# A change to a kernel

A Trainium2 kernel in raw Bass for eight cores. Each change is traced through the code before it is run; then its result is given, and at the end why.

## The inputs

From the reference program:

~~~python
kernel_name = 'mk_seq_preln_d1_jaxref_1024_be196f'
def setup_inputs(seed: int = 0):
    np.random.seed(seed)
    _w = jnp.asarray
    def _L0_attn_setup():
        import jax, jax.numpy as jnp
        import numpy as np
        B, T, E = (2, 2048, 1024)
        H, DH = (16, 64)
        DKV = 256
        DR = 32
        def _rope(x):
            d = x.shape[-1]
            t = x.shape[-2]
            half = d // 2
            inv = 1.0 / 10000.0 ** (jnp.arange(half, dtype=jnp.float32) / half)
            ang = jnp.arange(t, dtype=jnp.float32)[:, None] * inv[None, :]
            cos, sin = (jnp.cos(ang), jnp.sin(ang))
            x1, x2 = (x[..., :half], x[..., half:])
            return jnp.concatenate([x1 * cos - x2 * sin, x2 * cos + x1 * sin], axis=-1)
        key = jax.random.key(seed)
        ks = jax.random.split(key, 9)
        s = 0.02
        return {'x': jax.random.normal(ks[0], (B, T, E), dtype=jnp.float32), 'Wq': jax.random.normal(ks[1], (E, H * DH), dtype=jnp.float32) * s, 'Wqr': jax.random.normal(ks[2], (E, H * DR), dtype=jnp.float32) * s, 'Wkr': jax.random.normal(ks[3], (E, DR), dtype=jnp.float32) * s, 'Wkvd': jax.random.normal(ks[4], (E, DKV), dtype=jnp.float32) * s, 'Wku': jax.random.normal(ks[5], (DKV, H * DH), dtype=jnp.float32) * s, 'Wvu': jax.random.normal(ks[6], (DKV, H * DH), dtype=jnp.float32) * s, 'Wo': jax.random.normal(ks[7], (E, E), dtype=jnp.float32) * s, 'lobo_log': jnp.zeros((H,), dtype=jnp.float32)}
    _L0_attn_in = _L0_attn_setup()
    def _L0_ffn_setup():
        import jax, jax.numpy as jnp
        import numpy as np
        HIDDEN = 1024
        INNER = 4096
        def _weight_quant(w):
            scale = 1.0 / jnp.clip(jnp.mean(jnp.abs(w)), 1e-05)
            wq = jnp.clip(jnp.round(w * scale), -1.0, 1.0) / scale
            return w + jax.lax.stop_gradient(wq - w)
        def _act_quant(x):
            scale = 127.0 / jnp.clip(jnp.max(jnp.abs(x), axis=-1, keepdims=True), 1e-05)
            xq = jnp.clip(jnp.round(x * scale), -128.0, 127.0) / scale
            return x + jax.lax.stop_gradient(xq - x)
        def _bitlinear(x, w):
            return jnp.einsum('bsi,oi->bso', _act_quant(x), _weight_quant(w))
        key = jax.random.key(seed)
        k0, k1, k2, k3 = jax.random.split(key, 4)
        x = jax.random.normal(k0, (4, 2048, HIDDEN), dtype=jnp.float32)
        w_gate = jax.random.normal(k1, (INNER, HIDDEN), dtype=jnp.float32) / np.sqrt(HIDDEN)
        w_up = jax.random.normal(k2, (INNER, HIDDEN), dtype=jnp.float32) / np.sqrt(HIDDEN)
        w_down = jax.random.normal(k3, (HIDDEN, INNER), dtype=jnp.float32) / np.sqrt(INNER)
        return {'x': x, 'w_gate': w_gate, 'w_up': w_up, 'w_down': w_down}
    _L0_ffn_in = _L0_ffn_setup()
    _d = {
        "L0_attn_x": _L0_attn_in["x"],
        "L0_attn_Wq": _L0_attn_in["Wq"],
        "L0_attn_Wqr": _L0_attn_in["Wqr"],
        "L0_attn_Wkr": _L0_attn_in["Wkr"],
        "L0_attn_Wkvd": _L0_attn_in["Wkvd"],
        "L0_attn_Wku": _L0_attn_in["Wku"],
        "L0_attn_Wvu": _L0_attn_in["Wvu"],
        "L0_attn_Wo": _L0_attn_in["Wo"],
        "L0_attn_lobo_log": _L0_attn_in["lobo_log"],
        "L0_ffn_w_gate": _L0_ffn_in["w_gate"],
        "L0_ffn_w_up": _L0_ffn_in["w_up"],
        "L0_ffn_w_down": _L0_ffn_in["w_down"],
    }
    _x0 = _d["L0_attn_x"]
    _d["L0_attn_x"] = jax.random.normal(jax.random.fold_in(jax.random.key(seed), 1), (16, 2048, 1024), dtype=_x0.dtype)
    del _x0
    return _d
~~~

## The kernel

This version passes the check below. Parts that the changes do not touch are left out, as marked.

~~~python
import math
from contextlib import ExitStack
import numpy as np
import ml_dtypes
import concourse.bass as bass
import concourse.mybir as mybir
from concourse.bass_utils import run_bass_kernel_spmd
# ... lines 8 to 13 stand in the diff
NCORE = 8
SEQ = 2
T = 2048
E = 1024
H, DH, DR, DKV = 16, 64, 32, 256
INNER = 4096
NST = 16
NTILE = SEQ * NST
NPAIR = H // 2
# ... lines 23 to 25 left out
MAGIC = 1.5 * 2.0 ** 23
def host_constants():
# ... lines 28 to 35 left out
    ang = np.arange(T, dtype=np.float64)[None, :] * inv[:, None]
    cos = np.concatenate([np.cos(ang), np.cos(ang)], axis=0)
    sin = np.concatenate([-np.sin(ang), np.sin(ang)], axis=0)
    c["c_tabq"] = np.concatenate(
        [np.full((DH, T), SCALE), cos * SCALE, sin * SCALE],
        axis=0).astype(np.float32)
    c["c_tabk"] = np.concatenate(
        [np.tile(cos, (4, 1)), np.tile(sin, (4, 1))],
        axis=1).astype(np.float32)
    return c
def build_program():
# ... lines 47 to 50 left out
    def din(name, shape, dtype):
        d[name] = nc.dram_tensor(name, shape, dtype, kind="ExternalInput").ap()
    def dscr(name, shape, dtype):
        return nc.dram_tensor(name, shape, dtype, kind="Internal").ap()
# ... lines 55 to 62 left out
    din("wgT", [E, INNER], F32)
    din("wuT", [E, INNER], F32)
    din("wdT", [INNER, E], F32)
# ... lines 66 to 68 left out
    din("c_tabq", [128, T], F32)
    din("c_tabk", [128, 2 * T], F32)
    out_d = nc.dram_tensor("out", [SEQ, T, E], F32, kind="ExternalOutput").ap()
    attnT_scr = dscr("attnT_scr", [SEQ, NPAIR, 128, T], BF16)
    w8_scr = dscr("w8_scr", [3, 128, 32768], FP8)
    wo_scr = dscr("wo_scr", [128, 8 * E], BF16)
    def sb(name, shape, dtype, scope=ctx):
        return scope.enter_context(nc.sbuf_tensor(name, shape, dtype))
    def pst(name, shape, dtype, scope=ctx):
        return scope.enter_context(nc.psum_tensor(name, shape, dtype))
    def sem(name):
        return ctx.enter_context(nc.semaphore(name))
    def sems(name, n):
        return [sem("%s%d" % (name, b)) for b in range(n)]
    def need(eng, s, n):
        if n > 0:
            eng.wait_ge(s, n)
    class Own:
        def __init__(self, name):
            self.s = sem(name)
            self.n = 0
        def count(self, inst):
            self.n += 1
            return inst.then_inc(self.s, 1)
        def settle(self, eng):
            if self.n:
                eng.wait_ge(self.s, self.n)
    vown = Own("vector_done")
    gown = Own("gpsimd_done")
    c_ident = sb("sb_c_ident", [128, 128], BF16)
    c_mask = sb("sb_c_mask", [128, 128], BF16)
    c_onesf = sb("sb_c_onesf", [128, 128], F32)
# ... lines 101 to 107 stand in the diff
    const_in = sem("const_in")
    lobo_exp = sem("lobo_exp")
    with nc.Block() as blk:
        @blk.sync
        def _(sync):
            for name, buf in (("c_ident", c_ident), ("c_mask", c_mask),
                              ("c_onesf", c_onesf), ("lobo4", lb4)):
                sync.dma_start(out=buf[:], in_=d[name]).then_inc(const_in, 16)
            sync.wait_ge(const_in, 16 * 4)
        @blk.scalar
        def _(scalar):
            scalar.wait_ge(const_in, 16 * 4)
            scalar.activation(out=c4[:], in_=lb4[:],
                              func=AF.Exp).then_inc(lobo_exp, 1)
        @blk.vector
        def _(vector):
            vown.count(vector.memset(epsc[:], EPS))
    att = ExitStack()
    hT = sb("hT", [128, 8 * T], BF16, att)
    V = sb("V", [128, NST * E], BF16, att)
    latT = sb("latT", [128, 2 * T], BF16, att)
# ... lines 129 to 132 left out
    wq32 = sb("wq32", [128, 8 * 256], F32, att)
    wqb = [sb("wqb%d" % b, [128, 8 * 256], BF16, att) for b in range(2)]
    QT = [[sb("QT%d%d" % (b, h), [128, T], BF16, att) for h in range(2)]
          for b in range(2)]
    KT = [[sb("KT%d%d" % (b, h), [128, T], BF16, att) for h in range(2)]
          for b in range(2)]
    tabq = sb("tabq", [128, T], F32, att)
    S = pst("S", [128, 4096], F32, att)
    hT3 = hT[:].rearrange("p (k t) -> p k t", k=8)
    latT3 = latT[:].rearrange("p (k t) -> p k t", k=2)
    a_x_in, a_st, a_std, a_h = (sems("a_x_in", 3), sem("a_stats"),
                                sem("a_std"), sem("a_h"))
    a_hT = sems("a_hT", 2)
    a_w_in, a_w = sems("a_w_in", 6), sem("a_w_bf16")
    a_wo_in, a_wo, a_wo_out = sems("a_wo_in", 2), sem("a_wo"), sems(
        "a_wo_out", 2)
    a_tab, a_kr_out = sem("a_tab_in"), sem("a_kr_out")
    a_lat_ps, a_lat = sem("a_lat_ps"), sem("a_lat")
    a_kr_ps, a_kr, a_krd = sem("a_kr_ps"), sem("a_kr_read"), sem("a_kr_done")
    a_v_ps, a_v = sem("a_v_ps"), sem("a_v")
    q_ps, q_ev = sem("q_ps"), sem("q_evicted")
    k_ps, k_ev = sem("k_ps"), sem("k_evicted")
    wq_in, wq_bf = sem("wq_in"), sem("wq_bf16")
    w_row, w_sum, w_mean = sem("w_row"), sem("w_sum"), sem("w_mean")
    def q_matmuls(tensor, ps, P, hd, c):
        for k in range(8):
            a = 256 * k + 128 * hd
            mm = tensor.matmul(
# ... lines 161 to 164 left out
    def k_matmuls(tensor, ps, p, hd, c):
        for k in range(2):
            a = E * k + 64 * (2 * p + hd)
            mm = tensor.matmul(
# ... lines 169 to 172 left out
    def q_evict(vector, ps, P, hd, c):
        vector.tensor_tensor(QT[P % 2][hd][:, 512 * c:512 * (c + 1)],
                             ps[:, 0:512], tabq[:, 512 * c:512 * (c + 1)],
                             ALU.mult).then_inc(q_ev, 1)
# ... lines 177 to 179 left out
    def load_wq(sync, P):
        p = P % NPAIR
        sync.dma_start(
            out=wq32[:].rearrange("p (k n) -> p k n", k=8),
            in_=d["wqp"].rearrange("(k p) n -> p k n", p=128)[
                :, :, 256 * p:256 * (p + 1)]).then_inc(wq_in, 16)
    def stage_prologue(s):
        sc = ExitStack()
# ... lines 188 to 202 left out
        with nc.Block() as blk:
            @blk.sync
            def _(sync):
# ... lines 206 to 227 left out
                for i in range(NST):
# ... lines 229 to 236 left out
                    if i == 4:
                        sync.wait_ge(wq_bf, P0 + 1)
# ... lines 239 to 256 left out
            def _(gpsimd):
                if s == 0:
                    for b, (src, dst) in enumerate(
# ... lines 260 to 262 left out
                        gpsimd.tensor_copy(out=dst[:],
                                           in_=src[:]).then_inc(a_w, 1)
                for x in range(2):
                    gpsimd.wait_ge(wq_in, 16 * (P0 + x + 1))
                    gpsimd.tensor_copy(out=wqb[x][:],
                                       in_=wq32[:]).then_inc(wq_bf, 1)
# ... lines 269 to 276 left out
            def _(vector):
# ... lines 278 to 292 left out
                def hidden(i):
# ... lines 294 to 299 left out
                    vector.tensor_scalar(
                        out=hb[i % 2][:], in0=xb[i % 3][:],
                        scalar1=mv[:, 2 * i:2 * i + 1],
                        scalar2=rs[:, i:i + 1], op0=ALU.subtract,
                        op1=ALU.mult).then_inc(a_h, 1)
                def rope(c):
# ... lines 306 to 309 left out
                    vown.count(vector.tensor_tensor(
                        kra[64:128, :], S[64:128, 1024:1536],
                        tabk[64:128, 512 * c:512 * (c + 1)], ALU.mult))
                    vector.tensor_tensor(
                        krb[64:128, :], S[64:128, 1536:2048],
                        tabk[64:128, T + 512 * c:T + 512 * (c + 1)],
                        ALU.mult).then_inc(a_kr, 1)
                    vown.settle(vector)
                    vector.wait_ge(a_kr, g + 1)
                    vector.tensor_tensor(
                        KT[0][0][64:128, 512 * c:512 * (c + 1)],
                        kra[64:128, :], krb[64:128, :],
                        ALU.add).then_inc(a_krd, 1)
                    vector.wait_ge(a_krd, g + 1)
                    for b, h in ((0, 1), (1, 0), (1, 1)):
                        vown.count(vector.tensor_copy(
# ... lines 326 to 328 left out
                for i in range(1, NST):
# ... lines 330 to 332 left out
                        rope(i // 4 - 2)
                hidden(NST - 1)
                for c in (2, 3):
                    rope(c)
                if s == 0:
                    vector.wait_ge(a_tab, 16)
                for m in range(8):
                    c, hd = divmod(m, 2)
# ... lines 341 to 351 stand in the diff
                        scalar1=1.0 / (INNER * E), scalar2=EPS, op0=ALU.mult,
                        op1=ALU.max))
                    vown.settle(vector)
                    vector.reciprocal(sw[:, 0:3], mw[:, 0:3]).then_inc(
                        w_mean, 1)
            @blk.scalar
            def _(scalar):
                def roots(c):
                    for i in range(4 * c, 4 * c + 4):
                        scalar.wait_ge(a_st, NST * s + i + 1)
# ... lines 362 to 365 left out
                def evict(c):
                    g = 4 * s + c
                    scalar.wait_ge(a_lat_ps, g + 1)
                    scalar.copy(
                        out=latT3[:, :, 512 * c:512 * (c + 1)],
                        in_=S[:, 0:1024].rearrange("p (k t) -> p k t", k=2)
                    ).then_inc(a_lat, 1)
                    for i in range(4 * c, 4 * c + 4):
                        scalar.wait_ge(a_v_ps, NST * s + i + 1)
                        scalar.copy(out=V[:, E * i:E * (i + 1)],
                                    in_=S[:, 2048:3072]).then_inc(a_v, 1)
# ... lines 377 to 386 left out
                for m in range(8):
                    c, hd = divmod(m, 2)
# ... lines 389 to 391 left out
            def _(tensor):
                for c in range(4):
# ... lines 394 to 399 left out
                    for m in range(2):
                        for k in range(8):
                            mm = tensor.matmul(
# ... lines 403 to 408 left out
                    mm.then_inc(a_lat_ps, 1)
                    need(tensor, a_kr, g)
                    for m in range(2):
                        for k in range(8):
                            mm = tensor.matmul(
# ... lines 414 to 417 left out
                                rhs=hT[:, T * k + 512 * c:
                                       T * k + 512 * (c + 1)],
                                start=(k == 0), stop=(k == 7))
                    mm.then_inc(a_kr_ps, 1)
                    tensor.wait_ge(a_lat, g + 1)
                    for i in range(4 * c, 4 * c + 4):
                        need(tensor, a_v, NST * s + i)
                        for k in range(2):
                            for n in range(2):
                                mm = tensor.matmul(
                                    out=S[:, 2048 + 512 * n:
                                          2048 + 512 * (n + 1)],
                                    lhsT=latT[:, T * k + 128 * i:
                                              T * k + 128 * i + 128],
# ... lines 432 to 434 left out
                        mm.then_inc(a_v_ps, 1)
                tensor.wait_ge(wq_bf, P0 + 1)
                for m in range(8):
                    c, hd = divmod(m, 2)
                    need(tensor, k_ev, 8 * P0 + m)
                    k_matmuls(tensor, S[:, 3072:3584], 0, hd,
                              c).then_inc(k_ps, 1)
                    need(tensor, q_ev, 8 * P0 + m)
                    q_matmuls(tensor, S[:, 3584:4096], P0, hd, c).then_inc(
                        q_ps, 1)
                if s == 1:
                    tensor.wait_ge(w_row, 3)
                    tensor.matmul(out=S[:, 0:3], lhsT=c_onesf[:],
                                  rhs=prow[:, 0:3], start=True,
                                  stop=True).then_inc(w_sum, 1)
        sc.close()
    NG = 64
    class Unit:
        pass
# ... lines 454 to 461 stand in the diff
            if Gl < NG:
# ... lines 463 to 469 stand in the diff
                    npiece += 1
                    u.pieces.append((ring, col, min(1024, u.ki - col),
                                     hold[ring], npiece))
                    hold[ring] = (("exp", npiece),)
# ... lines 474 to 488 stand in the diff
    pv_ps = sem("pv_ps")
# ... lines 490 to 591 stand in the diff
                    for b in range(3):
                        sync.wait_ge(t_out[b], 16 * 32)
            @blk.tensor
            def _(tensor):
                def hold_for(waits):
                    for name, n in waits:
                        tensor.wait_ge(released[name], n)
                def scores(u):
                    q = QT[u.P % 2][u.hd]
                    kt = KT[u.P % 2][u.hd]
                    for slot, col, w, waits, k in u.pieces:
                        hold_for(waits)
                        o = 1024 * slot
                        for b in range(0, w, 512):
                            ww = min(512, w - b)
                            end = col + b + ww == u.ki
                            mm = tensor.matmul(
                                out=S[:, o + b:o + b + ww],
                                lhsT=q[:, 128 * u.i:128 * u.i + 128],
                                rhs=kt[:, col + b:col + b + ww],
                                start=True, stop=not end)
                        if end:
                            mm = tensor.matmul(
                                out=S[:, o + w - 128:o + w], lhsT=c_ident[:],
                                rhs=c_mask[:], start=False, stop=True)
# ... lines 617 to 634 stand in the diff
                        for part, src in enumerate((hi, lo)):
                            mm = tensor.matmul(
                                out=S[:, o + 128 * r:o + 128 * r + 128],
                                lhsT=src[Gl % 2][:, 128 * r:128 * r + 128],
# ... lines 639 to 645 stand in the diff
                            u = unit(Gl, n4)
                            if u.n == 0:
# ... lines 648 to 654 stand in the diff
                            slot, waits = kq_slot[m]
                            tensor.wait_ge(wq_bf, P + 1)
                            hold_for(waits)
                            o = 1024 * slot
                            k_matmuls(tensor, S[:, o:o + 512], P % NPAIR, hd,
# ... lines 660 to 746 stand in the diff
                            u = unit(Gl, n4)
                            U = 32 * u.P + u.n
                            scalar.wait_ge(s_nm, U + 1)
# ... lines 750 to 803 stand in the diff
                        h3 = hi[b][:].rearrange("p (u c) -> p u c", u=4)
                        l3 = lo[b][:].rearrange("p (u c) -> p u c", u=4)
                        gown.count(gpsimd.tensor_copy(out=h3, in_=rb))
# ... lines 807 to 832 stand in the diff
        stage_attention(s)
    att.close()
    ffn = ExitStack()
    f_w_in, f_wo_in = sems("f_w_in", 12), sem("f_wo_in")
    f_at_in, f_x_in = sems("f_at_in", 2), sems("f_x_in", 2)
    f_o_ps, f_x2, f_h2 = sem("f_o_ps"), sem("f_x2"), sem("f_h2")
    f_xq, f_xqT = sem("f_xq"), sems("f_xqT", 2)
    f_g_ps, f_u_ps, f_d_ps = sem("f_g_ps"), sem("f_u_ps"), sem("f_d_ps")
    f_gate, f_gup, f_q, f_gT = (sem("f_gate"), sem("f_gup"), sem("f_gupq"),
                                sem("f_gT"))
    f_o, f_out = sem("f_o"), sems("f_out", 2)
    f_var, f_std = sem("f_var"), sem("f_std")
# ... lines 845 to 869 left out
    with nc.Block() as blk:
# ... lines 871 to 932 left out
        def _(tensor):
            def project(t):
                tensor.wait_ge(f_at_in[t % 2], 16 * (t // 2 + 1))
                need(tensor, f_x2, t)
                for k in range(8):
                    for n in range(2):
                        mm = tensor.matmul(
# ... lines 940 to 943 left out
                mm.then_inc(f_o_ps, 1)
            tensor.wait_ge(f_wo_in, 16)
            project(0)
            for t in range(NTILE + 1):
                if t < NTILE:
                    tensor.wait_ge(f_xqT[t % 2], 16 * (t // 2 + 1))
                    for Q in range(4):
                        u = 4 * t + Q
                        for x, ps, wsb, free, done in (
# ... lines 953 to 957 left out
                            for k in range(8):
                                for n in range(2):
                                    a = INNER * k + 1024 * Q + 512 * n
                                    mm = tensor.matmul(
# ... lines 962 to 966 left out
                            mm.then_inc(done, 1)
                        if Q == 1 and t + 1 < NTILE:
                            project(t + 1)
                if t > 0:
# ... lines 971 to 975 left out
                    for k in range(32):
                        for n in range(2):
                            a = E * k + 512 * n
                            mm = tensor.matmul(
# ... lines 980 to 983 left out
                    mm.then_inc(f_d_ps, 1)
# ... lines 985 to 1003 left out
        def _(vector):
            def hidden(t):
# ... lines 1006 to 1008 left out
                vector.tensor_tensor(x2t[:], psO[:], xb[t % 2][:],
                                     ALU.add).then_inc(f_x2, 1)
# ... lines 1011 to 1048 left out
                vector.tensor_scalar(
                    out=xq[:], in0=h2[:], scalar1=MAGIC, scalar2=None,
                    op0=ALU.subtract).then_inc(f_xq, 1)
            def product(t, Q):
# ... lines 1053 to 1057 left out
                vector.tensor_tensor(gup[:, q4], psU[:], gates[u % 2][:],
                                     ALU.mult).then_inc(f_gup, 1)
# ... lines 1060 to 1063 left out
            def rounding(t):
# ... lines 1065 to 1082 left out
                for Q in range(4):
# ... lines 1084 to 1088 left out
                    vector.tensor_scalar(
                        out=gupq[:, q4], in0=gup[:, q4], scalar1=MAGIC,
                        scalar2=None, op0=ALU.subtract).then_inc(f_q, 1)
            def output(t):
# ... lines 1093 to 1095 left out
                vector.scalar_tensor_tensor(
                    out=osb[t % 2][:], in0=psD[:], scalar=fd[:, t:t + 1],
                    in1=x2[t % 3][:], op0=ALU.mult, op1=ALU.add).then_inc(
# ... lines 1099 to 1150 left out
~~~

## The check

Each version is built for the chip and then run in the instruction-level simulator with its race detector on. The run must end, and the outputs must be finite and agree with the reference within bounds. A version can fail by a data race, a semaphore race, a deadlock, NaN or inf, wrong values, a read of memory that it has not written, or a refusal by the build. The simulator fills memory that was never written with NaN and refuses most reads of bytes that still belong to an earlier tile.

## Change 1, to the kernel above

~~~diff
--- before.py
+++ after.py
@@ -8,6 +8,7 @@
 F32 = mybir.dt.float32
 BF16 = mybir.dt.bfloat16
 FP8 = mybir.dt.float8e4
+U32 = mybir.dt.uint32
 AF = mybir.ActivationFunctionType
 ALU = mybir.AluOpType
 AX = mybir.AxisListType
@@ -101,7 +102,6 @@
     c4 = sb("c4", [128, 32], F32)
     lb4 = sb("lb4", [128, 32], F32)
     epsc = sb("epsc", [128, 1], F32)
-    accb = sb("accb", [128, 48], F32)
     prow = sb("prow", [128, 4], F32)
     mw = sb("mw", [128, 4], F32)
     sw = sb("sw", [128, 4], F32)
@@ -341,11 +341,6 @@
                     vector.wait_ge(q_ps, 8 * P0 + m + 1)
                     q_evict(vector, S[:, 3584:4096], P0, hd, c)
                 if s == 1:
-                    for wi in range(3):
-                        vector.tensor_reduce(
-                            out=prow[:, wi:wi + 1],
-                            in_=accb[:, 16 * wi:16 * wi + 16], axis=AX.X,
-                            op=ALU.add).then_inc(w_row, 1)
                     vector.wait_ge(w_sum, 1)
                     vown.count(vector.tensor_scalar(
                         out=mw[:, 0:3], in0=S[:, 0:3],
@@ -454,8 +449,8 @@
     units, kq_slot, pv_slot = [], {}, {}
     ring = 0
     npiece = 0
-    for Gg in range(SEQ * NG + SEQ):
-        sq, Gl = divmod(Gg, NG + 1)
+    for Gg in range(SEQ * (NG + 2)):
+        sq, Gl = divmod(Gg, NG + 2)
         if Gl == 0:
             hold = [(), (), (), ()]
         for n4 in range(4):
@@ -463,7 +458,8 @@
                 u = Unit()
                 u.P = NPAIR * sq + Gl // 8
                 u.n = 4 * (Gl % 8) + n4
-                u.i, u.hd = u.n // 2, u.n % 2
+                u.hd, u.r = n4 // 2, 1 - n4 % 2
+                u.i = 15 - Gl % 8 if u.r else Gl % 8
                 u.ki = 128 * (u.i + 1)
                 u.pieces = []
                 for col in range(0, u.ki, 1024):
@@ -474,15 +470,15 @@
                     ring = (ring + 1) % 4
                 u.last = npiece
                 units.append(u)
-            if n4 == 1 and Gl < NG - 8:
+            if n4 == 1 and Gl >= 2:
+                g = NG * sq + Gl - 2
+                pv_slot[g] = (ring, hold[ring])
+                hold[ring] = (("at", g + 1),)
+                ring = (ring + 1) % 4
+            if n4 == 3 and Gl < NG - 8:
                 m = 8 * (NPAIR * sq + Gl // 8 + 1) + Gl % 8
                 kq_slot[m] = (ring, hold[ring])
                 hold[ring] = (("q", m + 1), ("k", m + 1))
-                ring = (ring + 1) % 4
-            if n4 == 3 and Gl >= 1:
-                g = NG * sq + Gl - 1
-                pv_slot[g] = (ring, hold[ring])
-                hold[ring] = (("at", g + 1),)
                 ring = (ring + 1) % 4
     s_ps, s_nm, s_exp = sem("scores_ps"), sem("s_negmax"), sem("s_exp")
     p_T = sems("p_transposed", 4)
@@ -490,102 +486,91 @@
     d_sum, d_rec, d_hl = sem("den_sum"), sem("den_rec"), sem("den_hilo")
     r_ps, r_sb = sem("r_ps"), sem("r_sb")
     at_sb, at_out = sem("at_sb"), sems("at_out", 2)
-    w_in, w_abs = sems("w_abs_in", 2), sem("w_abs")
+    w_in, w_pos, w_abs = sems("w_abs_in", 4), sem("w_pos"), sem("w_abs")
     t_in, t_c, t_q, t_out = (sems("t_in", 4), sem("t_c"), sem("t_q"),
                              sems("t_out", 3))
     released = {"exp": s_exp, "q": q_ev, "k": k_ev, "at": at_sb}
     def weight_piece(c):
-        wi, k = divmod(c, 16)
-        w3 = d[("wgT", "wuT", "wdT")[wi]].rearrange("(k p) n -> p k n", p=128)
-        if wi == 2:
-            return w3[:, 2 * k:2 * k + 2, :]
-        return w3[:, k // 2:k // 2 + 1, 2048 * (k % 2):2048 * (k % 2 + 1)]
-    def ternary_count(Gl):
-        return (0, 1, 1, 1, 2, 2, 2, 3)[Gl % 8] if Gl < NG else 0
+        wi, a = divmod(c, 32)
+        w = d[("wgT", "wuT", "wdT")[wi]]
+        k, off = divmod(1024 * a, w.shape[1])
+        return w.rearrange("(k p) n -> p k n", p=128)[:, k, off:off + 1024]
+    def pieces_of(Gl):
+        a = 3 * (Gl // 2) + Gl % 2
+        return range(a, a + 1 + Gl % 2) if 0 <= Gl < NG else range(0)
     def stage_attention(s):
         sc = ExitStack()
-        Pb = [sb("P%d_%d" % (s, b), [128, T], BF16, sc) for b in range(4)]
-        PT = [[sb("PT%d_%d%d" % (s, b, h), [128, NST * 256], BF16, sc)
+        Pb = [sb("P%d_%d" % (s, b), [128, 1024 if b % 2 else T], BF16, sc)
+              for b in range(4)]
+        PT = [[sb("PT%d_%d%d" % (s, b, h), [128, 24 * 128], BF16, sc)
                for h in range(2)] for b in range(2)]
-        PT4 = [[PT[b][h][:].rearrange("p (r j q) -> p r j q", r=2, q=128)
-                for h in range(2)] for b in range(2)]
         nm = sb("nm%d" % s, [128, 8], F32, sc)
         nmt = sb("nmt%d" % s, [128, 4], F32, sc)
-        den = [sb("den%d_%d" % (s, b), [128, 8], F32, sc) for b in range(2)]
+        den = [sb("den%d_%d" % (s, b), [128, 6], F32, sc) for b in range(2)]
         dsum = [sb("dsum%d_%d" % (s, b), [128, 4], F32, sc) for b in range(2)]
         rec = [sb("rec%d_%d" % (s, b), [128, 4], F32, sc) for b in range(2)]
         hi = [sb("hi%d_%d" % (s, b), [128, 256], BF16, sc) for b in range(2)]
         lo = [sb("lo%d_%d" % (s, b), [128, 256], BF16, sc) for b in range(2)]
         Rs = sb("Rs%d" % s, [128, 256], F32, sc)
         atb = [sb("atb%d_%d" % (s, b), [128, 256], BF16, sc) for b in range(2)]
+        wr = [sb("wr%d_%d" % (s, b), [128, 1024], F32, sc) for b in range(4)]
         if s == 0:
-            wst = [sb("wst%d" % b, [128, 2048], F32, sc) for b in range(2)]
+            acc = sb("wacc", [128, 1024], F32, sc)
         else:
-            wr = [sb("wr%d" % b, [128, 1024], F32, sc) for b in range(4)]
             w8 = [sb("w8o%d" % b, [128, 1024], FP8, sc) for b in range(3)]
         def unit(Gl, n4):
             return units[32 * NPAIR * s + 4 * Gl + n4]
         with nc.Block() as blk:
             @blk.sync
             def _(sync):
-                stat = 0
-                tl = ts = 0
+                def load_weights(Gl):
+                    for c in pieces_of(Gl):
+                        if s == 0:
+                            need(sync, w_abs, c - 3)
+                        else:
+                            need(sync, t_q, c - 3)
+                        sync.dma_start(
+                            out=wr[c % 4][:], in_=weight_piece(c)).then_inc(
+                                (w_in if s == 0 else t_in)[c % 4], 16)
+                load_weights(0)
                 for Gl in range(NG + 2):
                     Gg = NG * s + Gl
                     for n4 in range(4):
                         if Gl < NG:
                             u = unit(Gl, n4)
                             sync.wait_ge(s_exp, u.last)
-                            if n4 < 2:
+                            if n4 == 0:
                                 need(sync, pv_ps, Gg - 1)
-                            r = n4 // 2
+                            o = 1024 * u.r
                             sync.dma_start_transpose(
-                                out=PT4[Gl % 2][u.hd][:, r, 0:u.i + 1, :],
+                                out=PT[Gl % 2][u.hd][:, o:o + u.ki].rearrange(
+                                    "p (j q) -> p j q", q=128),
                                 in_=Pb[n4][:, 0:u.ki]).then_inc(p_T[n4], 16)
                         if n4 == 0 and Gl % 8 == 1 and Gl < NG - 16:
                             P = NPAIR * s + Gl // 8 + 2
                             sync.wait_ge(wq_bf, P)
                             load_wq(sync, P)
-                        if n4 == 1 and Gl >= 2:
+                        if n4 == 2 and Gl >= 2:
                             p, g = divmod(Gl - 2, 8)
                             sync.wait_ge(at_sb, Gg - 1)
                             sync.dma_start(
-                                out=attnT_scr[s, p, :,
-                                              256 * g:256 * (g + 1)],
-                                in_=atb[Gl % 2][:]).then_inc(
-                                    at_out[Gl % 2], 16)
-                        if s == 0 and n4 == 3 and Gl < NG and Gl % 8 >= 2:
-                            need(sync, w_abs, stat - 1)
-                            sync.dma_start(
-                                out=wst[stat % 2][:].rearrange(
-                                    "p (k n) -> p k n",
-                                    k=(2 if stat >= 32 else 1)),
-                                in_=weight_piece(stat)).then_inc(
-                                    w_in[stat % 2], 16)
-                            stat += 1
-                        if s == 1 and n4 == 0:
-                            for x in range(ternary_count(Gl)):
-                                wi, a = divmod(tl, 32)
-                                src = d[("wgT", "wuT", "wdT")[wi]]
-                                k0, off = divmod(1024 * a, src.shape[1])
-                                need(sync, t_q, tl - 3)
-                                sync.dma_start(
-                                    out=wr[tl % 4][:],
-                                    in_=src.rearrange(
-                                        "(k p) n -> p k n", p=128)[
-                                            :, k0, off:off + 1024]).then_inc(
-                                                t_in[tl % 4], 16)
-                                tl += 1
-                        if s == 1 and n4 == 3 and Gl >= 1:
-                            for x in range(ternary_count(Gl - 1)):
-                                wi, a = divmod(ts, 32)
-                                sync.wait_ge(t_q, ts + 1)
+                                out=attnT_scr[s, p].rearrange(
+                                    "p (i q) -> p i q", q=128)[
+                                        :, g:16 - g:15 - 2 * g, :],
+                                in_=atb[Gl % 2][:].rearrange(
+                                    "p (r q) -> p r q", r=2)).then_inc(
+                                        at_out[Gl % 2], 16)
+                        if n4 == 2:
+                            load_weights(Gl + 1)
+                        if s == 1 and n4 == 3:
+                            for c in pieces_of(Gl - 1):
+                                wi, a = divmod(c, 32)
+                                sync.wait_ge(t_q, c + 1)
                                 sync.dma_start(
                                     out=w8_scr[wi, :, 1024 * a:
                                                1024 * (a + 1)],
-                                    in_=w8[ts % 3][:]).then_inc(
-                                        t_out[ts % 3], 16)
-                                ts += 1
+                                    in_=w8[c % 3][:]).then_inc(
+                                        t_out[c % 3], 16)
                 for b in range(2):
                     sync.wait_ge(at_out[b], 16 * (NG // 2) * (s + 1))
                 if s == 1:
@@ -617,18 +602,28 @@
                         mm.then_inc(s_ps, 1)
                 def pv(Gl, o):
                     p, g = divmod(Gl, 8)
-                    J = 2 * g + 2
-                    for j in range(J):
-                        r0 = 1 if j == J - 1 else 0
+                    for j in range(16 - g):
                         for hd in range(2):
                             a = E * j + 64 * (2 * p + hd)
-                            mm = tensor.matmul(
-                                out=S[64 * hd:64 * hd + 64,
-                                      o + 128 * r0:o + 256].rearrange(
-                                          "p (r q) -> p r q", q=128),
-                                lhsT=V[:, a:a + 64],
-                                rhs=PT4[Gl % 2][hd][:, r0:2, j, :],
-                                start=(j == 0), stop=(j == J - 1))
+                            pt = PT[Gl % 2][hd]
+                            if j <= g:
+                                mm = tensor.matmul(
+                                    out=S[64 * hd:64 * hd + 64,
+                                          o:o + 256].rearrange(
+                                              "p (r q) -> p r q", q=128),
+                                    lhsT=V[:, a:a + 64],
+                                    rhs=pt[:, 0:2048].rearrange(
+                                        "p (r j q) -> p r j q", r=2,
+                                        q=128)[:, :, j, :],
+                                    start=(j == 0), stop=False)
+                            else:
+                                mm = tensor.matmul(
+                                    out=S[64 * hd:64 * hd + 64,
+                                          o + 128:o + 256],
+                                    lhsT=V[:, a:a + 64],
+                                    rhs=pt[:, 1024 + 128 * j:
+                                           1152 + 128 * j],
+                                    start=False, stop=(j == 15 - g))
                     mm.then_inc(pv_ps, 1)
                 def reciprocals(Gl, o):
                     for r in range(2):
@@ -639,7 +634,7 @@
                                 rhs=c_ident[:], start=(part == 0),
                                 stop=(part == 1))
                     mm.then_inc(r_ps, 1)
-                for Gl in range(NG + 1):
+                for Gl in range(NG + 2):
                     Gg = NG * s + Gl
                     for n4 in range(4):
                         if Gl < NG:
@@ -648,7 +643,15 @@
                                 tensor.wait_ge(q_ev, 8 * (u.P + 1))
                                 tensor.wait_ge(k_ev, 8 * (u.P + 1))
                             scores(u)
-                        if n4 == 1 and Gl < NG - 8:
+                        if n4 == 1 and Gl >= 2:
+                            slot, waits = pv_slot[Gg - 2]
+                            hold_for(waits)
+                            tensor.wait_ge(d_hl, Gg - 1)
+                            reciprocals(Gl - 2, 1024 * slot + 512)
+                            for b in range(4):
+                                tensor.wait_ge(p_T[b], 16 * (Gg - 1))
+                            pv(Gl - 2, 1024 * slot)
+                        if n4 == 3 and Gl < NG - 8:
                             P = NPAIR * s + Gl // 8 + 1
                             m = 8 * P + Gl % 8
                             c, hd = divmod(Gl % 8, 2)
@@ -660,87 +663,94 @@
                                       c).then_inc(k_ps, 1)
                             q_matmuls(tensor, S[:, o + 512:o + 1024], P, hd,
                                       c).then_inc(q_ps, 1)
-                        if n4 == 3 and Gl >= 1:
-                            slot, waits = pv_slot[Gg - 1]
-                            for b in range(4):
-                                tensor.wait_ge(p_T[b], 16 * Gg)
-                            hold_for(waits)
-                            pv(Gl - 1, 1024 * slot)
-                            tensor.wait_ge(d_hl, Gg)
-                            reciprocals(Gl - 1, 1024 * slot + 512)
             @blk.vector
             def _(vector):
-                tq = 0
+                def maximum(u):
+                    U = 32 * u.P + u.n
+                    col = nm[:, U % 8:U % 8 + 1]
+                    if len(u.pieces) == 1:
+                        o = 1024 * u.pieces[0][0]
+                        vector.wait_ge(s_ps, u.last)
+                        vector.tensor_reduce(
+                            out=col, in_=S[:, o:o + u.ki], axis=AX.X,
+                            op=ALU.max, negate=True).then_inc(s_nm, 1)
+                        return
+                    h = 2 * u.hd
+                    need(vector, s_nm, U - 1)
+                    for x, (slot, c0, w, waits, k) in enumerate(u.pieces):
+                        o = 1024 * slot
+                        vector.wait_ge(s_ps, k)
+                        vown.count(vector.tensor_reduce(
+                            out=nmt[:, h + x:h + x + 1], in_=S[:, o:o + w],
+                            axis=AX.X, op=ALU.max, negate=True))
+                    vown.settle(vector)
+                    vector.tensor_tensor(col, nmt[:, h:h + 1],
+                                         nmt[:, h + 1:h + 2],
+                                         ALU.min).then_inc(s_nm, 1)
+                def magnitude(c):
+                    w = wr[c % 4][:].bitcast(U32)
+                    vector.wait_ge(w_in[c % 4], 16 * (c // 4 + 1))
+                    vector.tensor_scalar(
+                        out=w, in0=w, scalar1=0x7fffffff, scalar2=None,
+                        op0=ALU.bitwise_and).then_inc(w_pos, 1)
+                def ternary(c):
+                    vector.wait_ge(t_c, c + 1)
+                    need(vector, t_out[c % 3], 16 * (c // 3))
+                    vector.tensor_scalar(
+                        out=w8[c % 3][:], in0=wr[c % 4][:], scalar1=-1.0,
+                        scalar2=None, op0=ALU.max,
+                        saturate=False).then_inc(t_q, 1)
                 for Gl in range(NG + 2):
                     Gg = NG * s + Gl
                     for n4 in range(4):
                         if Gl < NG:
-                            u = unit(Gl, n4)
-                            U = 32 * u.P + u.n
-                            col = nm[:, U % 8:U % 8 + 1]
-                            if len(u.pieces) == 1:
-                                o = 1024 * u.pieces[0][0]
-                                vector.wait_ge(s_ps, u.last)
-                                vector.tensor_reduce(
-                                    out=col, in_=S[:, o:o + u.ki], axis=AX.X,
-                                    op=ALU.max, negate=True).then_inc(s_nm, 1)
-                            else:
-                                h = 2 * (U % 2)
-                                need(vector, s_nm, U - 1)
-                                for x, (slot, c0, w, waits, k) in enumerate(
-                                        u.pieces):
-                                    o = 1024 * slot
-                                    vector.wait_ge(s_ps, k)
-                                    vown.count(vector.tensor_reduce(
-                                        out=nmt[:, h + x:h + x + 1],
-                                        in_=S[:, o:o + w],
-                                        axis=AX.X, op=ALU.max, negate=True))
-                                vown.settle(vector)
-                                vector.tensor_tensor(
-                                    col, nmt[:, h:h + 1],
-                                    nmt[:, h + 1:h + 2],
-                                    ALU.min).then_inc(s_nm, 1)
-                        if n4 == 0 and Gl >= 2:
+                            maximum(unit(Gl, n4))
+                        if n4 == 1 and Gl >= 2:
                             b = Gl % 2
                             o = 1024 * pv_slot[Gg - 2][0]
                             vector.wait_ge(r_sb, Gg - 1)
+                            vector.wait_ge(pv_ps, Gg - 1)
                             need(vector, at_out[b], 16 * ((Gg - 2) // 2))
                             vector.tensor_tensor(
                                 atb[b][:], S[:, o:o + 256], Rs[:],
                                 ALU.mult).then_inc(at_sb, 1)
-                        if n4 == 1 and Gl < NG - 8:
+                        if n4 == 1 and 1 <= Gl <= NG:
+                            b = (Gl - 1) % 2
+                            vector.wait_ge(d_sum, Gg)
+                            vector.reciprocal(rec[b][:],
+                                              dsum[b][:]).then_inc(d_rec, 1)
+                        if n4 % 2 == 1:
+                            x = n4 // 2
+                            if s == 0:
+                                for c in pieces_of(Gl)[x:x + 1]:
+                                    magnitude(c)
+                            else:
+                                for c in pieces_of(Gl - 1)[x:x + 1]:
+                                    ternary(c)
+                        if s == 0 and n4 == 3 and Gl in (23, 44, 65):
+                            wi = Gl // 21 - 1
+                            vector.wait_ge(w_abs, 32 * (wi + 1))
+                            vector.tensor_reduce(
+                                out=prow[:, wi:wi + 1], in_=acc[:], axis=AX.X,
+                                op=ALU.add).then_inc(w_row, 1)
+                        if n4 == 3 and Gl < NG - 8:
                             P = NPAIR * s + Gl // 8 + 1
                             m = 8 * P + Gl % 8
                             c, hd = divmod(Gl % 8, 2)
                             o = 1024 * kq_slot[m][0] + 512
                             vector.wait_ge(q_ps, m + 1)
                             q_evict(vector, S[:, o:o + 512], P, hd, c)
-                        if n4 == 1 and 1 <= Gl <= NG:
-                            b = (Gl - 1) % 2
-                            vector.wait_ge(d_sum, Gg)
-                            vector.reciprocal(rec[b][:],
-                                              dsum[b][:]).then_inc(d_rec, 1)
-                        if s == 1 and n4 == 2 and Gl >= 1:
-                            for x in range(ternary_count(Gl - 1)):
-                                vector.wait_ge(t_c, tq + 1)
-                                need(vector, t_out[tq % 3], 16 * (tq // 3))
-                                vector.tensor_scalar(
-                                    out=w8[tq % 3][:], in0=wr[tq % 4][:],
-                                    scalar1=-1.0, scalar2=None, op0=ALU.max,
-                                    saturate=False).then_inc(t_q, 1)
-                                tq += 1
             @blk.scalar
             def _(scalar):
-                stat = 0
                 if s == 0:
                     scalar.wait_ge(lobo_exp, 1)
-                for Gl in range(NG + 1):
+                for Gl in range(NG + 2):
                     Gg = NG * s + Gl
                     for n4 in range(4):
-                        if n4 == 3 and Gl >= 1:
-                            o = 1024 * pv_slot[Gg - 1][0] + 512
-                            scalar.wait_ge(r_ps, Gg)
-                            need(scalar, at_sb, Gg - 1)
+                        if n4 == 0 and Gl >= 2:
+                            o = 1024 * pv_slot[Gg - 2][0] + 512
+                            scalar.wait_ge(r_ps, Gg - 1)
+                            need(scalar, at_sb, Gg - 2)
                             scalar.copy(out=Rs[:],
                                         in_=S[:, o:o + 256]).then_inc(r_sb, 1)
                         if Gl < NG:
@@ -750,54 +760,75 @@
                             need(scalar, p_T[n4], 16 * (U // 4))
                             for x, (slot, c0, w, waits, k) in enumerate(
                                     u.pieces):
+                                a = 4 + u.hd if x else 2 * u.r + u.hd
                                 scalar.activation(
                                     out=Pb[n4][:, c0:c0 + w],
                                     in_=S[:, 1024 * slot:1024 * slot + w],
                                     func=AF.Exp,
                                     bias=nm[:, U % 8:U % 8 + 1],
-                                    accum_out=den[Gl % 2][
-                                        :, 4 * x + n4:4 * x + n4 + 1]
+                                    accum_out=den[Gl % 2][:, a:a + 1]
                                 ).then_inc(s_exp, 1)
-                        if n4 == 1 and Gl < NG - 8:
+                        if n4 == 3 and Gl < NG - 8:
                             P = NPAIR * s + Gl // 8 + 1
                             m = 8 * P + Gl % 8
                             c, hd = divmod(Gl % 8, 2)
                             o = 1024 * kq_slot[m][0]
                             scalar.wait_ge(k_ps, m + 1)
                             k_evict(scalar, S[:, o:o + 512], P, hd, c)
-                        if s == 0 and n4 == 3 and Gl >= 1 \
-                                and (Gl - 1) % 8 >= 2:
-                            scalar.wait_ge(w_in[stat % 2],
-                                           16 * (stat // 2 + 1))
-                            scalar.activation(
-                                out=wst[stat % 2][:], in_=wst[stat % 2][:],
-                                func=AF.Abs,
-                                accum_out=accb[:, stat:stat + 1]).then_inc(
-                                    w_abs, 1)
-                            stat += 1
             @blk.gpsimd
             def _(gpsimd):
-                tq = 0
                 if s == 1:
                     gpsimd.wait_ge(w_mean, 1)
+                def sum_of_magnitudes(c):
+                    wi, a = divmod(c, 32)
+                    w = wr[c % 4]
+                    gpsimd.wait_ge(w_pos, c + 1)
+                    if a == 0:
+                        need(gpsimd, w_row, wi)
+                        gpsimd.tensor_copy(out=acc[:],
+                                           in_=w[:]).then_inc(w_abs, 1)
+                        return
+                    gpsimd.wait_ge(w_abs, c)
+                    gpsimd.tensor_tensor(acc[:], acc[:], w[:],
+                                         ALU.add).then_inc(w_abs, 1)
+                def rounded(c):
+                    wi = c // 32
+                    w = wr[c % 4]
+                    gpsimd.wait_ge(t_in[c % 4], 16 * (c // 4 + 1))
+                    gown.count(gpsimd.tensor_scalar(
+                        out=w[:], in0=w[:], scalar1=sw[:, wi:wi + 1],
+                        scalar2=MAGIC, op0=ALU.mult, op1=ALU.add))
+                    gown.settle(gpsimd)
+                    gpsimd.tensor_scalar(
+                        out=w[:], in0=w[:], scalar1=MAGIC, scalar2=1.0,
+                        op0=ALU.subtract, op1=ALU.min).then_inc(t_c, 1)
                 for Gl in range(NG + 1):
                     Gg = NG * s + Gl
+                    b = (Gl - 1) % 2
                     if Gl >= 1:
-                        b = (Gl - 1) % 2
-                        p, g = divmod(Gl - 1, 8)
-                        u = unit(Gl - 1, 3)
-                        gpsimd.wait_ge(s_exp, u.last)
+                        p = (Gl - 1) // 8
+                        gpsimd.wait_ge(s_exp, unit(Gl - 1, 3).last)
                         need(gpsimd, d_rec, Gg - 2)
-                        if g >= 4:
-                            gown.count(gpsimd.tensor_tensor(
-                                dsum[b][:], den[b][:, 0:4], den[b][:, 4:8],
-                                ALU.add))
-                            gown.settle(gpsimd)
+                        gown.count(gpsimd.tensor_tensor(
+                            dsum[b][:], den[b][:, 0:4],
+                            c4[:, 4 * p:4 * p + 4], ALU.add))
+                        gown.settle(gpsimd)
                         gpsimd.tensor_tensor(
-                            dsum[b][:],
-                            dsum[b][:] if g >= 4 else den[b][:, 0:4],
-                            c4[:, 4 * p:4 * p + 4], ALU.add).then_inc(
-                                d_sum, 1)
+                            dsum[b][:, 2:4], dsum[b][:, 2:4], den[b][:, 4:6],
+                            ALU.add).then_inc(d_sum, 1)
+                    if Gl % 8 == 2 and Gl < NG - 16:
+                        P = NPAIR * s + Gl // 8 + 2
+                        gpsimd.wait_ge(wq_in, 16 * (P + 1))
+                        need(gpsimd, q_ps, 8 * (P - 1))
+                        gpsimd.tensor_copy(out=wqb[P % 2][:],
+                                           in_=wq32[:]).then_inc(wq_bf, 1)
+                    if s == 0:
+                        for c in pieces_of(Gl - 1):
+                            sum_of_magnitudes(c)
+                    else:
+                        for c in pieces_of(Gl):
+                            rounded(c)
+                    if Gl >= 1:
                         gpsimd.wait_ge(d_rec, Gg)
                         need(gpsimd, r_ps, Gg - 2)
                         rb = rec[b][:].unsqueeze(2).to_broadcast([128, 4, 64])
@@ -807,26 +838,6 @@
                         gown.settle(gpsimd)
                         gpsimd.tensor_tensor(l3, rb, h3,
                                              ALU.subtract).then_inc(d_hl, 1)
-                    if Gl % 8 == 2 and Gl < NG - 16:
-                        P = NPAIR * s + Gl // 8 + 2
-                        gpsimd.wait_ge(wq_in, 16 * (P + 1))
-                        need(gpsimd, q_ps, 8 * (P - 1))
-                        gpsimd.tensor_copy(out=wqb[P % 2][:],
-                                           in_=wq32[:]).then_inc(wq_bf, 1)
-                    if s == 1:
-                        for x in range(ternary_count(Gl)):
-                            wi = tq // 32
-                            w = wr[tq % 4]
-                            gpsimd.wait_ge(t_in[tq % 4], 16 * (tq // 4 + 1))
-                            gown.count(gpsimd.tensor_scalar(
-                                out=w[:], in0=w[:], scalar1=sw[:, wi:wi + 1],
-                                scalar2=MAGIC, op0=ALU.mult, op1=ALU.add))
-                            gown.settle(gpsimd)
-                            gpsimd.tensor_scalar(
-                                out=w[:], in0=w[:], scalar1=MAGIC,
-                                scalar2=1.0, op0=ALU.subtract,
-                                op1=ALU.min).then_inc(t_c, 1)
-                            tq += 1
         sc.close()
     for s in range(SEQ):
         stage_prologue(s)
~~~

### Trace

1. The hunks, in order.
 - `U32` is added. `accb` is removed.
 - The `accb` reductions leave the s == 1 prologue. That block was the printed source of `w_row`.
 - Slot planner: `NG + 2` trips per sequence. Units pair row tile `15 - g` (r = 1) with `g` (r = 0). pv moves to n4 == 1 with lag 2, and kq moves to n4 == 3.
 - Semaphores: `w_in` goes from 2 to 4, and `w_pos` is new. `pieces_of` replaces `ternary_count`.
 - Buffers: `Pb[1]` and `Pb[3]` become 1024 wide, `PT` 3072, `den` 6. `wr` x4 now exists in both stages. `acc` is new for s = 0, and `wst` is gone.
 - Sync: transposes to new offsets, strided store of `attnT_scr`, `load_weights`.
 - Tensor: pv split at j <= g, reciprocals before pv, both at n4 == 1 of trip Gl for group Gl-2.
 - Vector: `maximum`, `magnitude`, `ternary`, the `acc` reduction at Gl 23, 44, 65, and q_evict at n4 == 3.
 - Scalar: `Rs` copy at n4 == 0 with lag 2, new `den` columns, Abs removed.
 - GpSimd: sums of magnitudes, `dsum` reordered, weight work placed before the hi/lo split.

2. Shapes. For g = 0, r = 1 gives i = 15 and ki = 2048; r = 0 gives i = 0 and ki = 128. For g = 7 they are i = 8, ki = 1152 and i = 7, ki = 1024. So n4 0 and 2 always have two pieces, and n4 1 and 3 one piece that fits 1024. `PT` r = 1 starts at 1024 and ends at most at 3072 = 24*128. Closed.

3. pv indices. For j <= g <= 7 the view `pt[:, 0:2048]` yields 128j and 1024+128j, one column block for each r. For larger j, `1024 + 128 * j` is r = 1 alone, up to j = 15-g. The first matmul (j = 0) starts both halves of the bank; the rest add. The heads write partitions 0-63 and 64-127, so different quadrants; the Trainium skill's PSUM page makes a start clear only the bank in the quadrants written. The reciprocals sit at +512 columns, the slot's other bank. Closed.

4. Denominators. `a = 4 + u.hd if x else 2 * u.r + u.hd` fills columns 0-5. `dsum[b][:, 2:4]` adds `den[b][:, 4:6]`, which is r = 1 of each head. hi/lo blocks of 64 by 2r+hd match `128 * r` in reciprocals. The first add is settled before the second. The store `[:, g:16 - g:15 - 2 * g, :]` names i = g and 15-g: (0, 15) at g = 0 and (7, 8) at g = 7. Closed.

5. Ring. A full trip takes A0 A1 B PV C0 C1 D KQ: eight allocations, so PV and KQ share one slot. PV at Gl waits on q and k of trip Gl-1; KQ waits on "at" g+1, which the vector performs at n4 == 1 of the same trip. A waits on exp of C of the previous trip. Does ACT's `Rs` copy ahead of exp(A) block? It waits on `r_ps` >= Gg-1 from Tensor n4 == 1; before that point Tensor needs only exp of trip Gl-1, kq of trip Gl-1, and `d_hl` >= Gg-1. So ordinary trips progress, provided GpSimd finishes trip Gl-1's `d_hl`.

6. `PT` reuse: Sync `need(sync, pv_ps, Gg - 1)` at n4 == 0 covers group Gl-2. `Pb`: `need(scalar, p_T[n4], 16 * (U // 4))`, with U // 4 = Gg. Both close.

7. Weight pieces. `a = 3 * (Gl // 2) + Gl % 2`: Gl 0 gives 0; Gl 1 gives 1, 2; Gl 2 gives 3; Gl 63 gives 94, 95. All 96 pieces are covered. Buffer reuse: load c needs `w_abs` >= c-3, after piece c-4. Load 5 is issued at Sync Gl = 2 and needs piece 1, summed in GpSimd trip 2. Closed for ordinary pieces.

8. The changeover between weights. Piece 32 is the first of the second weight. For Gl = 21, a = 3*10+1 = 31, so `pieces_of(21)` is 31, 32. GpSimd sums `pieces_of(Gl - 1)`, so both fall in its trip 22. Piece 31 raises `w_abs` to 32. Piece 32 has a == 0 and wi = 1, so `need(gpsimd, w_row, wi)` waits for `w_row` >= 1 before overwriting `acc`.

9. Who raises `w_row`? In the printed code after the removal, only Vector: `if s == 0 and n4 == 3 and Gl in (23, 44, 65)`. For Gl = 23, wi = 0; it waits for `w_abs` >= 32, which is met. Can Vector reach Gl = 23, n4 == 3 while GpSimd stands in trip 22? Vector must first pass n4 == 1 of trip 23.

10. That step has `vector.wait_ge(r_sb, Gg - 1)`, so `r_sb` >= 22. ACT produces number 22 at its trip 23, n4 == 0, after `scalar.wait_ge(r_ps, Gg - 1)`, `r_ps` >= 22. Tensor produces that at trip 23, n4 == 1, after `tensor.wait_ge(d_hl, Gg - 1)`, `d_hl` >= 22.

11. GpSimd raises `d_hl` once per trip from trip 1, so number 22 belongs to trip 22. In that trip the order is: `d_sum`, the wq block (not at 22, since 22 % 8 = 6), `for c in pieces_of(Gl - 1): sum_of_magnitudes(c)`, then `gpsimd.wait_ge(d_rec, Gg)` and the hi/lo operations ending in `d_hl`. The increment stands after the wait of piece 32.

12. The circle: GpSimd trip 22 waits for `w_row` 1 from Vector trip 23 n4 == 3; Vector waits for `r_sb` 22 from ACT; ACT for `r_ps` 22 from Tensor; Tensor for `d_hl` 22 from GpSimd. Could an engine bypass its own wait? Each wait stands in that engine's single instruction stream. Vector is doubly held: its n4 == 1 reciprocal also needs `d_sum` >= 23, which is GpSimd trip 23.

13. Do the other changeovers matter? Piece 64: for Gl = 42, a = 63, so [63]; Gl = 43 gives 64, 65, summed in GpSimd trip 44. Vector's trip 44 reduction needs `r_sb` 43, hence `d_hl` 43 from GpSimd trip 43, and `d_sum` 44, issued earlier in trip 44. That changeover is free; only the first is closed into a circle.

14. Remaining places. `magnitude` clears the sign bit on a uint32 view; the Trainium skill's scalar-operand page says that in raw-bit mode AND is exact on the 32-bit lane and immediates are raw patterns. `w_pos` orders it before GpSimd, and `w_abs` orders successive `acc` adds. Stage 0 space: `wst` (16 KiB) becomes `wr` plus `acc` (20 KiB), while `PT` drops 8 KiB and `Pb` 4 KiB, so there is no growth.

15. Weighing. Layout, PSUM banks and buffer reuse close. The circle of step 12 is certain on every schedule and arises in the first sequence at trips 22/23, before any output is complete. The forecast is a deadlock.

Verdict before the run: it deadlocks (chance of passing: 3 in 100).

### Result

The version deadlocked.

~~~text
DeadlockException: Deadlock detected!
simulate(): machine quiescent with 5 timeline(s) still parked — deadlock:
  Core 0: PL waits for DVE, DVE waits for ACT, ACT waits for PE, PE waits for PL.
  Core 0: PL is stuck at I-9392 (EventSemaphore, just before kernel.py:788): w_row (Sem139) is 0 and must be >= 1. DVE I-6715 (TensorReduce, kernel.py:733) would add 1, but comes 20 instructions after I-6695, where DVE is stuck; 2 more instructions would add to it.
  Core 0: DVE is stuck at I-6695 (EventSemaphore, just before kernel.py:714): r_sb (Sem154) is 21 and must be >= 22. ACT I-8307 (TensorCopy, kernel.py:754) would add 1, but comes 2 instructions after I-8305, where ACT is stuck; 106 more instructions would add to it.
  Core 0: ACT is stuck at I-8305 (EventSemaphore, just before kernel.py:754): r_ps (Sem153) is 21 and must be >= 22. PE I-3297 (Matmult, kernel.py:631) would add 1, but comes 4 instructions after I-3293, where PE is stuck; 106 more instructions would add to it.
  Core 0: PE is stuck at I-3293 (EventSemaphore, just before kernel.py:631): den_hilo (Sem152) is 21 and must be >= 22. PL I-9398 (TensorTensor, kernel.py:839) would add 1, but comes 6 instructions after I-9392, where PL is stuck; 106 more instructions would add to it.
  Core 0: SP is stuck at I-1186 (EventSemaphore, just before kernel.py:545): s_exp (Sem144) is 138 and must be >= 140. ACT I-8310 (Activation, kernel.py:764) would add 1, but comes 5 instructions after I-8305, where ACT is stuck; 629 more instructions would add to it.
~~~

## Trying a fix

Steps 9 to 12 of the trace found it: PL's missing `w_row` 1 stands behind DVE's wait for `r_sb` 22, thence ACT's `r_ps` 22 and PE's `den_hilo` 22, which PL raises later in trip 22. The fault is 23 in `Gl in (23, 44, 65)`; the first reduction can stand in Vector trip 22.

~~~diff
--- before.py
+++ after.py
@@ -728,5 +728,5 @@
                                 for c in pieces_of(Gl - 1)[x:x + 1]:
                                     ternary(c)
-                        if s == 0 and n4 == 3 and Gl in (23, 44, 65):
+                        if s == 0 and n4 == 3 and Gl in (22, 44, 65):
                             wi = Gl // 21 - 1
                             vector.wait_ge(w_abs, 32 * (wi + 1))
~~~

Vector trip 22 passes with `r_sb` 21. Piece 31 then raises `w_abs` to 32 before GpSimd asks for `w_row`, and the reduction needs nothing later. `22 // 21 - 1` is still 0. Piece 32 overwrites `acc` only after the reduction, so no race arises. Trips 44 and 65 keep their free order. What remains is a fault hidden behind the deadlock, in the second half of stage 0 or in stage 1; the printed counts there close. Chance of passing: 88 in 100.

The patched version passed the check.

The patched version passed (it was not run on a chip), so the simulator met neither the ring nor a fault behind it; the run does not prove other schedules or each closed doubt on its own. The patch cures the fault and keeps the whole change. It gives up some slack: Vector in trip 22 waits for a sum that Pool makes in that same trip. Trip 23 at n4 == 0, ahead of `vector.wait_ge(r_sb, Gg - 1)`, would be another place.

## Why change 1 failed

The rule comes from the code and the message: each engine runs its waits in program order, so a count raised behind a blocked wait does not arrive until that wait is met.

Before the change no such wait stood in the loop. Each weight piece had its own column of `accb`, and the reductions stood in the next prologue, so no piece had to wait for a reduction. A chip would hang too (not run): the Trainium skill's page on hangs lists unsatisfiable semaphore waits as a cause.

The trace in hindsight. The forecast was right. Step 11 decided it, by placing the increment of `d_hl` behind the wait of piece 32, and step 12 closed the ring that the message prints. Step 13 holds on recount, and the patched version bears it out: it leaves the reduction at trip 44, which the failing run did not reach, and passes. The patch leaves the lines of steps 2 to 7 alone, and the simulator met no fault in them.

To carry over. When a reduction that frees an accumulator moves into a pipelined loop, find the trip in which the next group's first piece waits for it, and check that the reducing engine can reach it without a count the waiting engine raises only later. Test every changeover, since the piece schedule can align differently at each.
